# A change to a kernel

A Trainium2 kernel in raw Bass. Each change is traced through the code before it is run; then its result is given, and at the end why.

## The inputs

From the reference program:

~~~python
kernel_name = 'mk_cond_resid_d4_seqx_r4_b0f486'
~~~

The reference program's inputs, by name, type and shape:

~~~text
x: float32 [4, 512, 256]
cond_1024: float32 [4, 256]
L0_cond_w_q: float32 [256, 256]
L0_cond_b_q: float32 [256]
L0_cond_w_k: float32 [256, 256]
L0_cond_b_k: float32 [256]
L0_cond_w_v: float32 [256, 256]
L0_cond_b_v: float32 [256]
L0_cond_w_o: float32 [256, 256]
L0_cond_b_o: float32 [256]
L0_cond_w_f1: float32 [256, 1024]
L0_cond_b_f1: float32 [1024]
L0_cond_w_f2: float32 [1024, 256]
L0_cond_b_f2: float32 [256]
L0_cond_w_ada: float32 [256, 1536]
L0_cond_b_ada: float32 [1536]
L1_cond_W_z: float32 [256, 256]
L1_cond_U_z: float32 [256, 256]
L1_cond_C_z: float32 [256, 256]
L1_cond_b_z: float32 [256]
L1_cond_W_r: float32 [256, 256]
L1_cond_U_r: float32 [256, 256]
L1_cond_C_r: float32 [256, 256]
L1_cond_b_r: float32 [256]
L1_cond_W: float32 [256, 256]
L1_cond_U: float32 [256, 256]
L1_cond_C: float32 [256, 256]
L1_cond_b: float32 [256]
L2_cond_W_router: float32 [8, 512]
L2_cond_router_bias: float32 [8]
L2_cond_s_w1: float32 [2, 512, 256]
L2_cond_s_w3: float32 [2, 512, 256]
L2_cond_s_w2: float32 [2, 256, 512]
L2_cond_r_w1: float32 [8, 256, 256]
L2_cond_r_w2: float32 [8, 256, 256]
L3_cond_gate_w: float32 [768, 4]
L3_cond_gate_b: float32 [4]
L3_cond_time_w: float32 [256, 8]
L3_cond_time_b: float32 [8]
L3_cond_ew1: float32 [4, 256, 1024]
L3_cond_eb1: float32 [4, 1024]
L3_cond_ew2: float32 [4, 1024, 256]
L3_cond_eb2: float32 [4, 256]
L3_cond_sw1: float32 [256, 1024]
L3_cond_sb1: float32 [1024]
L3_cond_sw2: float32 [1024, 256]
L3_cond_sb2: float32 [256]
~~~

## The kernel

This version passes the check below. Parts that the changes do not touch are left out, as marked.

~~~python
import math
from contextlib import ExitStack
import concourse.bass as bass
from concourse import mybir
import numpy as np
ALU = mybir.AluOpType
ACT = mybir.ActivationFunctionType
AX = mybir.AxisListType
F32 = mybir.dt.float32
F32R = mybir.dt.float32r
BF16 = mybir.dt.bfloat16
F16 = mybir.dt.float16
I32 = mybir.dt.int32
P = 128
B, S, D = 4, 512, 256
NT = S // P
H = 16
HD = D // H
FF = 1024
EPS = 1e-7
EPS2 = EPS * EPS
MAX_TANH = float(np.float32(1.0 - 1e-5))
ATANH_MAX = float(np.arctanh(np.float64(np.float32(1.0 - 1e-5))))
# ... lines 24 to 33 stand in the diff
N_SHARED, N_ROUTED = 2, 8
HID_S, HID_R = 512, 256
PRODUCTS = ((0, 0), (0, 1), (1, 0))
WN = 2 * FF + FF // P * D
L2_SHAPES = ((N_SHARED, 2, HID_S), (N_SHARED, 2, HID_S), (N_SHARED, HID_S // P, D), (N_ROUTED, 2, HID_R), (N_ROUTED, HID_R // P, D))
L2_COLS = sum(e * k * n for e, k, n in L2_SHAPES)
def piece_of(w, at, n):
    return w[0][:, at:at + n] if at < WN else w[1][:, at - WN:at - WN + n]
def parts_of(w, n):
    at = sum(e * k * c for e, k, c in L2_SHAPES[:n])
    e, k, c = L2_SHAPES[n]
    return piece_of(w, at, e * k * c).rearrange("p (e k c) -> p e k c", e=e, k=k)
def vector_columns(dve, step, ready, done, at):
    count = {"step": 0, "ready": 0, "done": 0}
    def link(ins):
        count["step"] += 1
        ins.then_inc(step, 1)
        dve.wait_ge(step, at("step", count["step"]))
    def ask(ins):
        count["ready"] += 1
        ins.then_inc(ready, 1)
        dve.wait_ge(ready, at("ready", count["ready"]))
    def answered():
        count["done"] += 1
        dve.wait_ge(done, at("done", count["done"]))
    def newton(y, v, t):
        answered()
        link(dve.tensor_tensor(t, y, y, ALU.mult))
        link(dve.scalar_tensor_tensor(t, t, -0.5, v, ALU.mult, ALU.mult))
        link(dve.scalar_tensor_tensor(y, t, 1.5, y, ALU.add, ALU.mult))
    def clamp(ss, root, out, t):
        ask(dve.tensor_scalar(ss, ss, EPS2, None, ALU.max))
        newton(root, ss, t)
        link(dve.tensor_scalar(out, root, ATANH_MAX, 1.0, ALU.mult, ALU.min))
    return link, ask, answered, newton, clamp, count
def scalar_columns(act, step, ready, done, at):
    count = {"step": 0, "ready": 0}
    def arrive():
        count["ready"] += 1
        act.wait_ge(ready, at("ready", count["ready"]))
    def rsqrt(dst, src, tmp):
        arrive()
        count["step"] += 1
        act.activation(tmp, src, ACT.Ln).then_inc(step, 1)
        act.wait_ge(step, at("step", count["step"]))
        act.activation(dst, tmp, ACT.Exp, scale=-0.5).then_inc(done, 1)
    return arrive, rsqrt, count
def norm_columns(dve, columns, c, BS, MV):
    link, ask, answered, newton, _clamp, _count = columns
# ... lines 83 to 120 left out
def project_to_heads(nc, x, cond_t, w_qkv, b_qkv, w_ada, b_ada, ada, X, QKV, HF, C, ident):
    W = B * NT
    with ExitStack() as ctx:
        def sb(name, shape, dt=F32):
            return ctx.enter_context(nc.sbuf_tensor(name, shape, dt))
        def sem(name):
            return ctx.enter_context(nc.semaphore(name))
# ... lines 128 to 133 left out
        UT = sb("u_t", [P, NT, 2, P])
        SQ = sb("squares_qkv", [P, 2, 3 * D])
# ... lines 136 to 138 left out
        SSH = sb("head_ss", [P, W, 3 * H])
        HR = sb("head_rsqrt", [P, W, 3 * H])
        HT = sb("head_tmp", [P, W, 3 * H])
        LT = sb("log_tmp", [P, W, 3 * H])
        T3 = sb("qkv_cols", [P, 4, 3 * W])
        JKA = sb("junk_act", [P, D])
        PS = ctx.enter_context(nc.psum_tensor("ps_qkv", [P, 8, 512], F32))
        loads, cond_in = sem("loads"), sem("cond_in")
        cond_ready, ada_mm, ada_done = sem("cond_ready"), sem("ada_mm"), sem("ada_done")
        dve_step, act_step, cols_ready, cols_done = sem("dve_step"), sem("act_step"), sem("cols_ready"), sem("cols_done")
# ... lines 149 to 153 left out
        def c(n):
            return C[:, n, :]
        def at(kind, n):
            return n
        def parts(j):
            return ((0, 512, 2 + 2 * (j % 2)), (512, 768, 3 + 2 * (j % 2)))
        with nc.Block() as block:
# ... lines 161 to 201 left out
            def _(act):
                act.preload_act_table_set("natural_log_exp_and_others")
                arrive, rsqrt, count = scalar_columns(act, act_step, cols_ready, cols_done, at)
                norm_scalars(act, arrive, rsqrt, cols_done, c)
                act.sem_inc(raw_copied, 1)
                for i in range(B):
# ... lines 208 to 215 left out
                    for j in range(NT):
                        act.wait_ge(qkv_mm, i * NT + j + 1)
                        for a, z, bk in parts(j):
                            ins = act.activation(flat_qkv[:, bass.ds(i * NT + j, 1), a:z], PS[:, bk:bk + 1, 0:z - a], ACT.Copy)
# ... lines 220 to 229 left out
            def _(dve):
# ... lines 231 to 235 left out
                link, ask, answered, newton, clamp, count = columns
                for n in range(W):
                    ins = dve.bn_stats(BS[:, n, :], X[:, n, :])
# ... lines 239 to 250 left out
                for m in (1, 4):
                    dve.tensor_scalar(ada[:, :, m, :], ada[:, :, m, :], 1.0, None, ALU.add).then_inc(cond_ready, 1)
                dve.wait_ge(cond_ready, 3)
                for i in range(B):
                    for j in range(NT):
                        tile = bass.ds(i * NT + j, 1)
                        u = U[:, j:j + 1, :]
                        dve.scalar_tensor_tensor(u, X[:, tile, :], MV[:, 0, tile], ada[:, bass.ds(i, 1), 1, :],
                                                 ALU.subtract, ALU.mult).then_inc(centred, 1)
                    for j in range(NT):
                        tile = bass.ds(i * NT + j, 1)
                        u = U[:, j:j + 1, :]
                        dve.wait_ge(centred, i * NT + j + 1)
                        dve.scalar_tensor_tensor(u, u, C[:, 18, tile], ada[:, bass.ds(i, 1), 0, :],
# ... lines 265 to 267 left out
                clamp(c(7), c(8), c(19), c(16))
                def sum_squares(i, j):
                    dve.wait_ge(qkv_sq, i * NT + j + 1)
                    dve.tensor_reduce(SSH[:, bass.ds(i * NT + j, 1), :].rearrange("p a h -> p (a h)"),
                                      SQ[:, j % 2, :].rearrange("p (h d) -> p h d", d=HD), AX.X, ALU.add).then_inc(sq_summed, 1)
                for i in range(B):
                    for j in range(NT):
                        tile = bass.ds(i * NT + j, 1)
                        dve.wait_ge(raw_copied, i * NT + j + 2)
                        dve.scalar_tensor_tensor(flat_qkv[:, tile, :], flat_qkv[:, tile, :], C[:, 19, tile],
                                                 bias_qkv[:].unsqueeze(1), ALU.mult, ALU.add).then_inc(qkv_out, 1)
# ... lines 279 to 281 left out
                dve.wait_ge(sq_summed, W + 1)
                def by_head(t):
                    return t[:].rearrange("p n (t h) -> p (n t) h", h=H)
                link(dve.tensor_reduce(T3[:, 0, :], by_head(SSH), AX.X, ALU.add))
                ask(dve.tensor_scalar(T3[:, 0, :], T3[:, 0, :], EPS2, None, ALU.max))
                ask(dve.tensor_scalar(SSH[:], SSH[:], EPS2, None, ALU.max))
                newton(T3[:, 1, :], T3[:, 0, :], T3[:, 2, :])
                link(dve.tensor_scalar(T3[:, 1, :], T3[:, 1, :], ATANH_MAX, 1.0, ALU.mult, ALU.min))
                link(dve.tensor_scalar(T3[:, 1, :], T3[:, 1, :], TO_HEADS, None, ALU.mult))
# ... lines 291 to 297 stand in the diff
        def sem(name):
            return ctx.enter_context(nc.semaphore(name))
# ... lines 300 to 317 stand in the diff
        HT = sb("o_tmp", [P, NT, H])
# ... lines 319 to 588 stand in the diff
        def sb(name, shape, dt=F32):
            return ctx.enter_context(nc.sbuf_tensor(name, shape, dt))
        def sem(name):
            return ctx.enter_context(nc.semaphore(name))
        W1 = [sb(f"w_f1_{n}", [P, 2, FF], F32R) for n in ("high", "low")]
        W2 = [sb(f"w_f2_{n}", [P, FF // P, D], F32R) for n in ("high", "low")]
        bias_f1 = sb("bias_f1", [P, FF])
        bias_f2 = sb("bias_f2", [P, D])
        X1 = sb("x1", [P, W, D])
        X2 = sb("x2", [P, NT, D])
        U = XU
        US = sb("u_clamped", [P, NT, D])
        UT = [sb(f"u_ff_t_{n}", [P, NT, 2, P], F32R) for n in ("high", "low")]
# ... lines 602 to 606 left out
        BS = sb("bn_ff", [P, W, 6])
        MV = sb("mean_var_ff", [P, 2, W])
        JKA = sb("junk_act_ff", [P, FF])
        JKV = sb("junk_dve_ff", [P, NT, D])
        PS = ctx.enter_context(nc.psum_tensor("ps_ff", [P, 8, 512], F32))
        loads = sem("loads_ff")
        dve_step, act_step, cols_ready, cols_done = sem("dve_step_f"), sem("act_step_f"), sem("cols_ready_f"), sem("cols_done_f")
        gained, dotted, scaled, moved, counted = (
            sem("gained"), sem("dotted"), sem("scaled"), sem("moved"), sem("counted"))
# ... lines 616 to 622 left out
        def c(n):
            return C[:, n, :]
        def at(kind, n):
            return n
        def bank(n, a=0, z=512):
            return PS[:, n, a:z]
        with nc.Block() as block:
            @block.sync
            def _(sp):
                for dst, src in ((F1, w_f1), (F2, w_f2)):
                    sp.dma_start(dst, src.rearrange("(k p) n -> p k n", p=P)).then_inc(loads, 16)
                for dst, src in ((bias_f1, b_f1), (bias_f2, b_f2)):
# ... lines 635 to 637 left out
            def _(pe):
# ... lines 639 to 683 left out
            def _(act):
                act.preload_act_table_set("natural_log_exp_and_others")
                arrive, rsqrt, count = scalar_columns(act, act_step, cols_ready, cols_done, at)
                def squares(i, j, rows, column, before):
                    act.wait_ge(squared, i * NT + j + before + 1)
                    act.activation(JKA[:, 0:rows.shape[-1]], rows, ACT.Square,
                                   accum_out=C[:, column, bass.ds(i * NT + j, 1)]).then_inc(squared, 1)
# ... lines 691 to 748 left out
            def _(dve):
# ... lines 750 to 752 left out
                def mobius(r, A, src, gain, squared_before):
# ... lines 754 to 759 left out
                    else:
                        for i in range(B):
# ... lines 762 to 765 left out
                            for j in range(NT):
                                tile = bass.ds(i * NT + j, 1)
                                dve.wait_ge(gained, i * NT + j + 1)
                                dve.scalar_tensor_tensor(JKV[:, j:j + 1, :], src[:, tile, :], 1.0, A[:, tile, :], ALU.mult, ALU.mult,
                                                         accum_out=C[:, 16, tile]).then_inc(dotted, 1)
# ... lines 771 to 821 left out
                for i in range(B):
# ... lines 823 to 827 left out
                    def add_bias(j):
                        dve.wait_ge(h_mm, i * NT + j + 1)
                        for n in range(2):
                            dve.tensor_tensor(HB[:, j, n * 512:n * 512 + 512], bank(2 * (j % 2) + n),
                                              bias_f1[:, n * 512:n * 512 + 512], ALU.add).then_inc(h_out, 1)
                    def copy_out(j):
                        dve.wait_ge(ff_mm, i * NT + j + 1)
                        dve.tensor_copy(FO[:, bass.ds(i * NT + j, 1), :], PS[:, j:j + 1, 0:D]).then_inc(ff_copied, 1)
                    for j in range(NT - 1):
                        add_bias(j)
                    for j in range(NT):
                        dve.wait_ge(h_high, i * NT + j + 1)
                        dve.tensor_tensor(HTR[1][:, j % 2, :], PS[:, 4:6, :].rearrange("p a b -> p (a b)"),
                                          HTR[0][:, j % 2, :].bitcast(F32), ALU.subtract).then_inc(h_low, 1)
                        if j == 0:
                            add_bias(NT - 1)
# ... lines 844 to 846 left out
                    dve.wait_ge(squared, (i + 1) * NT + 2 * W + 1)
                clamp(c(7), c(8), c(19), c(16))
                dve.wait_ge(ff_copied, W + 1)
                for i in range(B):
                    for j in range(NT):
                        tile = bass.ds(i * NT + j, 1)
                        dve.scalar_tensor_tensor(FO[:, tile, :], FO[:, tile, :], C[:, 19, tile], bias_f2[:].unsqueeze(1),
# ... lines 854 to 856 left out
                for i in range(B):
                    def add_input(j):
                        dve.wait_ge(moved, i * NT + j + W + 1)
                        dve.tensor_tensor(X2[:, j:j + 1, :], X2[:, j:j + 1, :], X[:, bass.ds(i * NT + j, 1), :], ALU.add).then_inc(x_out, 1)
# ... lines 861 to 867 left out
            def _(pool):
                for n, (w, (high, low)) in enumerate(((F1, W1), (F2, W2))):
                    pool.wait_ge(w_high, n + 1)
                    pool.tensor_tensor(low[:], w, high[:].bitcast(F32), ALU.subtract).then_inc(w_low, 1)
def hyperbolic_block(nc, x, cond_t, w_qkv, b_qkv, w_o, b_o, w_f1, b_f1, w_f2, b_f2, w_ada, b_ada, XT, ident, ident_bf):
    with ExitStack() as held:
        def sb(name, shape):
            return held.enter_context(nc.sbuf_tensor(name, shape, F32))
        X = sb("x_tokens", [P, B * NT, D])
        ada = sb("ada", [P, B, 6, D])
        C = sb("cols", [P, 24, B * NT])
        squared = held.enter_context(nc.semaphore("squared"))
# ... lines 880 to 886 stand in the diff
    NEXT_BLOCKS = L2_COLS // NEXT
    with ExitStack() as ctx:
        def sb(name, shape, dt=F32):
            return ctx.enter_context(nc.sbuf_tensor(name, shape, dt))
        def sem(name):
            return ctx.enter_context(nc.semaphore(name))
        Wf = sb("w_x_sb", [P, 2, 3 * D])
        Wx = sb("w_x_parts", [P, 3, 2, 3 * D], BF16)
        XP = sb("x_parts", [P, 2, 3, 2, CH * B], BF16)
        XR = sb("x_rest", [P, 2, CH * B])
# ... lines 897 to 918 left out
        WN = sb("next_weights", [P, 2, NEXT // 2])
        PS = ctx.enter_context(nc.psum_tensor("gate_sums", [P, 2, 3, 512], F32))
# ... lines 921 to 934 left out
        N, BODY = 2 * CH, 8 * CH
# ... lines 936 to 940 left out
        with nc.Block() as block:
            @block.sync
            def _(sp):
# ... lines 944 to 956 left out
            def _(pe):
# ... lines 958 to 982 left out
                def share(out, g, value, last=False):
                    parts, part = value
# ... lines 985 to 1000 left out
                for s in range(S):
                    half, t = s // CH % 2, s % CH
# ... lines 1003 to 1062 left out
                def link(ins):
                    count[0] += 1
                    ins.then_inc(prep, 1)
                    dve.wait_ge(prep, count[0])
# ... lines 1067 to 1187 left out
        def sb(name, shape, dt=F32):
            return ctx.enter_context(nc.sbuf_tensor(name, shape, dt))
        def sem(name):
            return ctx.enter_context(nc.semaphore(name))
# ... lines 1192 to 1210 left out
        PS = ctx.enter_context(nc.psum_tensor("ps2", [P, 8, 512], F32))
        OUT, PAIR, GATE = 0, 2, 6
        r_in, x_high, x_split, h_full, h_high = sem("router_in"), sem("x_high_2"), sem("x_split_2"), sem("h_full"), sem("h_high")
        step, rows_ready, logit_mm, scored = sem("router_step"), sem("rows_ready"), sem("logit_mm"), sem("scored")
# ... lines 1215 to 1333 left out
                def link(ins):
                    count[0] += 1
                    ins.then_inc(step, 1)
                    dve.wait_ge(step, count[0])
# ... lines 1338 to 1438 left out
        def sb(name, shape, dt=F32):
            return ctx.enter_context(nc.sbuf_tensor(name, shape, dt))
        def sem(name):
            return ctx.enter_context(nc.semaphore(name))
# ... lines 1443 to 1460 left out
        AT = sb("g_places", [B, TOP_K, NE])
# ... lines 1462 to 1476 left out
        PS = ctx.enter_context(nc.psum_tensor("ps3", [P, 8, 512], F32))
        w_in = [sem("e_weights_0"), sem("e_weights_1")]
        b_in, g_in = sem("e_biases"), sem("g_in")
        step, routed, route_mm, route_act = sem("g_step"), sem("routed"), sem("route_mm"), sem("route_act")
# ... lines 1481 to 1484 left out
        first_mm, activated, h_ready, second_mm, weighted, summed, stored = (
            sem("first_mm3"), sem("activated_s"), sem("hidden_ready3"), sem("second_mm3"), sem("weighted"),
            sem("summed"), sem("stored"))
# ... lines 1488 to 1504 left out
        def tokens(f, b):
            return XT[:, f, 0:XT_COLS].rearrange("p (t b) -> p b t", b=B)[:, b, :]
# ... lines 1507 to 1625 left out
                def link(ins):
                    count[0] += 1
                    ins.then_inc(step, 1)
                    dve.wait_ge(step, count[0])
# ... lines 1630 to 1744 left out
        ident = ctx.enter_context(nc.sbuf_tensor("ident", [P, P], F32))
        ident_bf = ctx.enter_context(nc.sbuf_tensor("ident_bf", [P, P], BF16))
# ... lines 1747 to 1779 left out
        both = np.concatenate([own(prefix + routed), own(prefix + shared)[None]])
# ... lines 1781 to 1807 left out
~~~

## The check

Each version is built for the chip and then run in the instruction-level simulator with its race detector on. The run must end, and the outputs must be finite and agree with the reference within bounds. A version can fail by a data race, a semaphore race, a deadlock, NaN or inf, wrong values, a read of memory that it has not written, or a refusal by the build. The simulator fills memory that was never written with NaN and refuses most reads of bytes that still belong to an earlier tile.

## Change 1, to the kernel above

~~~diff
--- before.py
+++ after.py
@@ -24,10 +24,6 @@
 def beta(a, b):
     return math.exp(math.lgamma(a) + math.lgamma(b) - math.lgamma(a + b))
 TO_HEADS = beta(HD / 2, 0.5) / beta(D / 2, 0.5)
-SLOTS = 8
-Q_SLOTS = ((0, 0, 1, 2), (0, 4, 1, 1), (1, 2, 1, 2), (1, 6, 1, 1), (2, 5, 2, 2))
-K_SLOTS = ((0, 0, 2, 2), (0, 5, 1, 1), (1, 1, 2, 2), (1, 7, 1, 1), (2, 4, 2, 2))
-L0_DVE_STEPS = 18
 CH = 16
 XT_COLS = B * S
 TOP_K = 2
@@ -291,7 +287,8 @@
                 newton(HR[:], SSH[:], HT[:])
                 link(dve.scalar_tensor_tensor(by_head(HF), by_head(HR), ATANH_MAX,
                                               T3[:, 1, :].unsqueeze(2).broadcast_to([P, 3 * W, H]), ALU.mult, ALU.min))
-def attend(nc, w_o, b_o, ada, X, QKV, HF, C, XU, ident, ident_bf, squared):
+def attend(nc, w_o, b_o, ada, X, QKV, HF, C, XU, ident, squared):
+    G = B * 16
     with ExitStack() as ctx:
         def sb(name, shape, dt=F32):
             return ctx.enter_context(nc.sbuf_tensor(name, shape, dt))
@@ -300,18 +297,13 @@
         Wo = sb("w_o_sb", [P, 2, D])
         bias_o = sb("bias_o", [P, D])
         UT = sb("attn_t", [P, NT, 2, P])
-        QS, R1 = (sb(name, [P, 2 * H, HD])[:] for name in ("qk_scaled", "qk_rest"))
-        JKA = sb("junk_attn", [P, D])
-        JKV = sb("junk_dve_attn", [P, 2, D])
-        PT = [sb(f"qk_parts_{n}", [P, 3, 2 * H, HD], BF16) for n in range(2)]
-        ST = sb("qk_stack", [P, 2 * H, SLOTS, HD], BF16)
-        QKT = sb("qk_t", [P, 2 * H, S], BF16)
-        VP = sb("v_ones", [P, NT, H, 32])
+        JKV = sb("junk_dve_attn", [P, 3, D])
+        mask = sb("head_mask", [P, 2])
+        QT = sb("q_t", [P, 2, 2, S])
+        KT = sb("k_t", [P, 2, 2, 2, S])
+        VP = sb("v_ones", [P, 2, NT, H, 32])
         PR = sb("probs", [P, 4, 2, S])
         OT = sb("o_t", [P, 4, S])
-        SQ = PR[:, 1, :, :].rearrange("p c t -> p (c t)").rearrange("p (j d) -> p j d", j=NT)
-        OV = PR[:, 0, :, :].rearrange("p c t -> p (c t)").rearrange("p (j h d) -> p j h d", j=NT, h=H)
-        AT = sb("tangent", [P, NT, D])
         SSH = sb("o_ss", [P, NT, H])
         HR = sb("o_rsqrt", [P, NT, H])
         OF = sb("o_factor", [P, NT, H])
@@ -319,270 +311,323 @@
         LT = sb("o_log", [P, NT, H])
         RS = sb("row_recip", [P, NT, H])
         PS = ctx.enter_context(nc.psum_tensor("ps_attn", [P, 8, 512], F32))
-        loads, v_cleared = sem("loads_o"), sem("v_cleared")
-        cut_step = sem("cut_step")
+        loads, v_cleared, mask_ready = sem("loads_o"), sem("v_cleared"), sem("mask_ready")
         dve_step, act_step, cols_ready, cols_done = sem("dve_step_a"), sem("act_step_a"), sem("cols_ready_a"), sem("cols_done_a")
-        stacked, stack_turned = sem("stacked"), sem("stack_turned")
-        stack_copied_v, stack_copied_a = sem("stack_copied_v"), sem("stack_copied_a")
+        qk_scaled, qk_turned, q_copied, k_copied, v_scaled = (
+            sem("qk_scaled"), sem("qk_turned"), sem("q_copied"), sem("k_copied"), sem("v_scaled"))
         scores_mm, probs_ready, pv_mm = sem("scores_mm"), sem("probs_ready"), sem("pv_mm")
         o_copied, o_turned, o_out, o_sq = sem("o_copied"), sem("o_turned"), sem("o_out"), sem("o_sq")
         attn_in, attn_turned, attn_copied = sem("attn_in"), sem("attn_turned"), sem("attn_copied")
         attn_mm, attn_out, gained, dotted = sem("attn_mm"), sem("attn_out"), sem("gained_a"), sem("dotted_a")
         def bank(n, a=0, z=512):
             return PS[:, n, a:z]
-        def bank_bf(n):
-            return PS[:, n, :].bitcast(BF16)
-        def flat(ap):
-            return ap.rearrange("p a b -> p (a b)")
-        STEPS = {"step": L0_DVE_STEPS, "ready": 2, "done": 2}
+        def dead(i, n):
+            return QKV[:, i * NT:(i + 1) * NT, :, :].rearrange("p n h d -> p (n h d)")[:, n * NT * D:(n + 1) * NT * D]
+        def OV(i, j):
+            return dead(i, 0).rearrange("p (j h d) -> p j h d", j=NT, h=H)[:, j, :, :]
+        def SQ(i, j):
+            return dead(i, 1)[:, j * D:j * D + D]
+        def AT(i, j):
+            return dead(i, 2)[:, j * D:j * D + D]
+        def turned_bank(i, j):
+            return (j, 0) if i == 0 else (7, 0)
+        def narrow_bank(i, j):
+            return (4 + j // 2, j % 2 * D) if i == B - 1 else (7, j % 2 * D)
+        def o_bank(i, j):
+            return j if i == B - 1 else 7
+        def head(hg, r):
+            return hg // 2 * 8 + 2 * r + hg % 2
         with nc.Block() as block:
             @block.sync
             def _(sp):
-                sp.dma_start(Wo[:], w_o.rearrange("(k p) n -> p k n", p=P)).then_inc(loads, 16)
+                rows = w_o.rearrange("(c r e d) n -> r e d c n", c=2, r=4, e=2)
+                for r in range(4):
+                    for e in range(2):
+                        sp.dma_start(Wo[e * 64 + r * HD:e * 64 + r * HD + HD, :, :], rows[r, e]).then_inc(loads, 16)
                 sp.dma_start(bias_o[:], b_o.rearrange("(a n) -> a n", a=1).broadcast_to([P, D])).then_inc(loads, 16)
             @block.tensor
             def _(pe):
-                pe.wait_ge(loads, 32)
-                def turn_stack(i, j):
-                    pe.wait_ge(stacked, i * NT * 10 + (j + 1) * 10)
-                    for g in range(4):
-                        n = j * 4 + g
-                        if n >= 2:
-                            pe.wait_ge((stack_copied_v, stack_copied_a)[n % 2], i * 8 + (n - 2) // 2 + 1)
-                        for h in range(8):
-                            mm = pe.transpose(bank_bf(6 + n % 2)[:, h * P:h * P + P],
-                                              flat(ST[:, g * 8 + h, :, :]), ident_bf[:])
-                        mm.then_inc(stack_turned, 1)
-                def attention(i):
-                    pe.wait_ge(stack_copied_v, i * 8 + 8)
-                    pe.wait_ge(stack_copied_a, i * 8 + 8)
-                    def scores(m):
-                        n, e = m // 2, m % 2
-                        hg, kt = n // 4, n % 4
-                        if m >= 3:
-                            pe.wait_ge(probs_ready, i * 32 + m - 2)
-                        for c in range(2):
-                            h = hg * 4 + e * 2 + c
-                            mm = pe.matmul(bank(2 * (m % 3) + c), QKT[:, H + h, kt * P:kt * P + P], QKT[:, h, :],
-                                           start=True, stop=True)
-                        mm.then_inc(scores_mm, 1)
-                    def weighted(n):
-                        hg, kt = n // 4, n % 4
-                        pe.wait_ge(probs_ready, i * 32 + 2 * n + 2)
-                        if kt == 0 and hg >= 2:
-                            pe.wait_ge(o_copied, i * 4 + hg - 1)
-                        for q in range(4):
-                            mm = pe.matmul(PS[32 * q:32 * q + 32, 6 + hg % 2, :], VP[:, kt, hg * 4 + q, :],
-                                           PR[:, (2 * n + q // 2) % 4, q % 2, :], start=(kt == 0), stop=(kt == 3),
-                                           skip_group_check=True)
-                        mm.then_inc(pv_mm, 1)
-                    for m in range(3):
-                        scores(m)
-                    for n in range(16):
-                        weighted(n)
-                        if 2 * n + 3 < 32:
-                            scores(2 * n + 3)
-                        if 2 * n + 4 < 32:
-                            scores(2 * n + 4)
-                def finish(i, following):
+                pe.wait_ge(loads, 144)
+                def turn_qk(i, j):
+                    pe.wait_ge(qk_scaled, i * NT + j + 1)
+                    if i and j:
+                        pe.wait_ge(q_copied, i * NT + j)
+                        pe.wait_ge(k_copied, i * NT + j)
+                    elif i > 1:
+                        pe.wait_ge(o_out, (i - 1) * NT)
+                    n, _ = turned_bank(i, j)
+                    src = QKV[:, i * NT + j, :, :].rearrange("p h d -> p (h d)")
+                    for a in range(4):
+                        mm = pe.transpose(bank(n, a * P, a * P + P), src[:, a * P:a * P + P], ident[:])
+                    mm.then_inc(qk_turned, 1)
+                def scores(g, half):
+                    i, hg, kt, m = g // 16, g // 4 % 4, g % 4, 2 * g + half
+                    if g % 16 == 0 and half == 0:
+                        pe.wait_ge(q_copied, (i + 1) * NT)
+                        pe.wait_ge(k_copied, (i + 1) * NT)
+                    if m >= 3:
+                        pe.wait_ge(probs_ready, m - 2)
+                    for r in (2 * half, 2 * half + 1):
+                        rows = slice(32 * r, 32 * r + 32)
+                        mm = pe.matmul(bank(2 * (m % 3) + r % 2), KT[rows, i % 2, hg % 2, hg // 2, kt * P:kt * P + P],
+                                       QT[rows, i % 2, hg // 2, :], start=True, stop=True)
+                    mm.then_inc(scores_mm, 1)
+                def weighted(g):
+                    i, hg, kt = g // 16, g // 4 % 4, g % 4
+                    pe.wait_ge(probs_ready, 2 * g + 2)
+                    if g % 16 == 0:
+                        pe.wait_ge(v_scaled, (i + 1) * NT)
+                    if kt == 0 and g:
+                        pe.wait_ge(o_copied, g // 4)
+                    for r in range(4):
+                        mm = pe.matmul(PS[32 * r:32 * r + 32, 6, :], VP[:, i % 2, kt, head(hg, r), :],
+                                       PR[:, (2 * g + r // 2) % 4, r % 2, :], start=(kt == 0), stop=(kt == 3),
+                                       skip_group_check=True)
+                    mm.then_inc(pv_mm, 1)
+                def turn_o(i, j):
                     pe.wait_ge(o_copied, i * 4 + 4)
-                    for j in range(NT):
-                        if j >= 2:
-                            pe.wait_ge(o_out, i * NT + j - 1)
-                        for g in range(4):
-                            mm = pe.transpose(bank(j % 2, g * P, g * P + P), OT[:, g, j * P:j * P + P], ident[:])
-                        mm.then_inc(o_turned, 1)
-                    if following is not None:
-                        for j in range(3):
-                            turn_stack(following, j)
-                    for j in range(NT):
-                        pe.wait_ge(attn_in, i * NT + j + 1)
+                    if i < B - 1:
+                        if j:
+                            pe.wait_ge(o_out, i * NT + j)
+                        elif i:
+                            pe.wait_ge(attn_out, i * NT)
+                    for hg in range(4):
+                        mm = pe.transpose(bank(o_bank(i, j), hg * P, hg * P + P), OT[:, hg, j * P:j * P + P], ident[:])
+                    mm.then_inc(o_turned, 1)
+                def turn_tangent(i, j):
+                    pe.wait_ge(attn_in, i * NT + j + 1)
+                    if i < B - 1:
                         if j >= 2:
                             pe.wait_ge(attn_copied, i * NT + j - 1)
-                        for k in range(2):
-                            mm = pe.transpose(bank(2 + j % 2, k * P, k * P + P), AT[:, j, k * P:k * P + P], ident[:])
-                        mm.then_inc(attn_turned, 1)
-                    for j in range(NT):
-                        pe.wait_ge(attn_copied, i * NT + j + 1)
-                        if j >= 2:
-                            pe.wait_ge(attn_out, i * NT + j - 1)
-                        for k in range(2):
-                            mm = pe.matmul(bank(4 + j % 2, 0, D), UT[:, j, k, :], Wo[:, k, :], start=(k == 0), stop=(k == 1))
-                        mm.then_inc(attn_mm, 1)
-                    if following is not None:
-                        turn_stack(following, 3)
+                        elif i < B - 2:
+                            pe.wait_ge(q_copied, (i + 3) * NT)
+                            pe.wait_ge(k_copied, (i + 3) * NT)
+                        else:
+                            pe.wait_ge(o_out, (i + 1) * NT)
+                    n, a = narrow_bank(i, j)
+                    for k in range(2):
+                        mm = pe.transpose(bank(n, a + k * P, a + k * P + P), AT(i, j)[:, k * P:k * P + P], ident[:])
+                    mm.then_inc(attn_turned, 1)
+                def out_product(i, j):
+                    pe.wait_ge(attn_copied, i * NT + (j + 1 if i == B - 1 else NT))
+                    if i < B - 1 and j >= 2:
+                        pe.wait_ge(attn_out, i * NT + j - 1)
+                    n, a = (j, 0) if i == B - 1 else narrow_bank(i, j)
+                    for k in range(2):
+                        mm = pe.matmul(bank(n, a, a + D), UT[:, j, k, :], Wo[:, k, :], start=(k == 0), stop=(k == 1),
+                                       skip_group_check=True)
+                    mm.then_inc(attn_mm, 1)
+                def between(g):
+                    i, n = g // 16, g % 16
+                    if i and n < 4:
+                        turn_o(i - 1, n)
+                    if i + 1 < B and 4 <= n < 8:
+                        turn_qk(i + 1, n - 4)
+                    if i and n in (10, 11):
+                        for j in (2 * n - 20, 2 * n - 19):
+                            turn_tangent(i - 1, j)
+                    if i and n in (12, 13):
+                        for j in (2 * n - 24, 2 * n - 23):
+                            out_product(i - 1, j)
                 for j in range(NT):
-                    turn_stack(0, j)
-                for i in range(B - 1):
-                    attention(i)
-                    finish(i, i + 1)
-                attention(B - 1)
-                finish(B - 1, None)
+                    turn_qk(0, j)
+                for half in range(2):
+                    scores(0, half)
+                for g in range(G):
+                    if g + 1 < G:
+                        for half in range(2):
+                            scores(g + 1, half)
+                    between(g)
+                    weighted(g)
+                for j in range(NT):
+                    turn_o(B - 1, j)
+                for j in range(NT):
+                    turn_tangent(B - 1, j)
+                for j in range(NT):
+                    out_product(B - 1, j)
             def c(n):
                 return C[:, n, 0:NT]
+            def at(kind, n):
+                return n
             @block.scalar
             def _(act):
                 act.preload_act_table_set("natural_log_exp_and_others")
                 act.sem_inc(squared, 1)
-                def copy_stack(i, j):
-                    for n in (4 * j + 1, 4 * j + 3):
-                        act.wait_ge(stack_turned, i * 16 + n + 1)
-                        g = n % 4
-                        act.activation(QKT[:, g * 8:g * 8 + 8, j * P:j * P + P],
-                                       bank_bf(7).rearrange("p (h t) -> p h t", t=P), ACT.Copy).then_inc(stack_copied_a, 1)
-                def attention(i):
-                    for m in range(32):
-                        act.wait_ge(scores_mm, i * 32 + m + 1)
-                        if m >= 4:
-                            act.wait_ge(pv_mm, i * 16 + m // 2 - 1)
+                arrive, rsqrt, count = scalar_columns(act, act_step, cols_ready, cols_done, at)
+                def square_o(i, j):
+                    act.wait_ge(o_out, i * NT + j + 1)
+                    act.activation(SQ(i, j), OV(i, j).rearrange("p h d -> p (h d)"), ACT.Square).then_inc(o_sq, 1)
+                for j in range(NT):
+                    act.wait_ge(qk_turned, j + 1)
+                    act.activation(QT[:, 0, :, j * P:j * P + P], bank(j, 0, D).rearrange("p (c t) -> p c t", c=2), ACT.Copy
+                                   ).then_inc(q_copied, 1)
+                for g in range(G):
+                    i, n = g // 16, g % 16
+                    for m in (2 * g, 2 * g + 1):
+                        act.wait_ge(scores_mm, m + 1)
+                        if g >= 2:
+                            act.wait_ge(pv_mm, g - 1)
                         act.activation(PR[:, m % 4, :, :], PS[:, 2 * (m % 3):2 * (m % 3) + 2, :], ACT.Exp,
                                        scale=1.0 / math.sqrt(HD)).then_inc(probs_ready, 1)
-                def finish(i, following):
-                    arrive, rsqrt, count = scalar_columns(act, act_step, cols_ready, cols_done, lambda kind, n: i * 2 + n)
-                    for j in range(NT):
-                        act.wait_ge(o_out, i * NT + j + 1)
-                        act.activation(SQ[:, j, :], flat(OV[:, j, :, :]), ACT.Square).then_inc(o_sq, 1)
-                    if following is not None:
-                        copy_stack(following, 0)
-                    rsqrt(HR[:], SSH[:], LT[:])
-                    if following is not None:
-                        copy_stack(following, 1)
-                    rsqrt(c(1), c(0), c(20))
-                    if following is not None:
-                        copy_stack(following, 2)
-                    for j in range(NT):
-                        act.wait_ge(attn_turned, i * NT + j + 1)
-                        act.activation(flat(UT[:, j, :, :]), bank(2 + j % 2, 0, D), ACT.Copy).then_inc(attn_copied, 1)
-                    for j in range(NT):
-                        act.wait_ge(attn_out, i * NT + j + 1)
-                        act.wait_ge(squared, i * NT + j + 1)
-                        act.activation(JKA[:].unsqueeze(1), XU[:, bass.ds(i * NT + j, 1), :], ACT.Square,
-                                       accum_out=C[:, 9, bass.ds(i * NT + j, 1)]).then_inc(squared, 1)
-                    if following is not None:
-                        copy_stack(following, 3)
+                    if i and 1 <= n < 5:
+                        square_o(i - 1, n - 1)
+                    if i and n == 6:
+                        rsqrt(HR[:], SSH[:], LT[:])
+                    if i and n == 8:
+                        rsqrt(c(1), c(0), c(20))
                 for j in range(NT):
-                    copy_stack(0, j)
-                for i in range(B - 1):
-                    attention(i)
-                    finish(i, i + 1)
-                attention(B - 1)
-                finish(B - 1, None)
+                    square_o(B - 1, j)
+                rsqrt(HR[:], SSH[:], LT[:])
+                rsqrt(c(1), c(0), c(20))
+                for j in range(NT):
+                    act.wait_ge(attn_turned, (B - 1) * NT + j + 1)
+                    n, a = narrow_bank(B - 1, j)
+                    act.activation(UT[:, j, :, :].rearrange("p k t -> p (k t)"), bank(n, a, a + D), ACT.Copy).then_inc(attn_copied, 1)
             @block.vector
             def _(dve):
-                dve.memset(VP[:], 0.0).then_inc(v_cleared, 1)
-                dve.wait_ge(v_cleared, 1)
-                dve.memset(VP[:, :, :, HD:HD + 1], 1.0).then_inc(v_cleared, 1)
-                dve.wait_ge(v_cleared, 2)
-                dve.wait_ge(loads, 32)
-                def tokens(i, j, a, z):
-                    return QKV[:, bass.ds(i * NT + j, 1), a:z, :].rearrange("p a h d -> p (a h) d")
-                def heads(i, j, a, z):
-                    return HF[:, bass.ds(i * NT + j, 1), a:z].rearrange("p a h -> p (a h)").unsqueeze(2).broadcast_to([P, z - a, HD])
-                def copy_stack(i, j):
-                    for n in (4 * j, 4 * j + 2):
-                        dve.wait_ge(stack_turned, i * 16 + n + 1)
-                        g = n % 4
-                        dve.tensor_copy(QKT[:, g * 8:g * 8 + 8, j * P:j * P + P],
-                                        bank_bf(6).rearrange("p (h t) -> p h t", t=P)).then_inc(stack_copied_v, 1)
-                def cut_parts(i, j):
-                    def cut(n, ins):
-                        ins.then_inc(cut_step, 1)
-                        dve.wait_ge(cut_step, i * NT * 5 + j * 5 + n + 1)
-                    p1, p2, p3 = (PT[j % 2][:, n, :, :] for n in range(3))
-                    cut(0, dve.tensor_tensor(QS, tokens(i, j, 0, 2 * H), heads(i, j, 0, 2 * H), ALU.mult))
-                    cut(1, dve.tensor_copy(p1, QS))
-                    cut(2, dve.tensor_tensor(R1, QS, p1, ALU.subtract))
-                    cut(3, dve.tensor_copy(p2, R1))
-                    cut(4, dve.tensor_tensor(p3, R1, p2, ALU.subtract))
-                def fill_stack(i, j, first=False):
-                    if not first:
-                        dve.wait_ge(stack_turned, i * 16 + j * 4)
-                    for half, copies in ((0, Q_SLOTS), (1, K_SLOTS)):
-                        hs = slice(half * H, half * H + H)
-                        for part, first, slot_step, n in copies:
-                            dst = ST[:, hs, first:first + slot_step * (n - 1) + 1:slot_step, :]
-                            src = PT[j % 2][:, part, hs, :].unsqueeze(2).broadcast_to([P, H, n, HD])
-                            dve.tensor_copy(dst, src).then_inc(stacked, 1)
+                link, ask, answered, newton, clamp, count = vector_columns(dve, dve_step, cols_ready, cols_done, at)
+                def scale_qk(i, j):
+                    qk = QKV[:, i * NT + j, 0:2 * H, :]
+                    dve.tensor_tensor(qk, qk, HF[:, i * NT + j, 0:2 * H].unsqueeze(2).broadcast_to([P, 2 * H, HD]),
+                                      ALU.mult).then_inc(qk_scaled, 1)
                 def scale_v(i, j):
-                    dve.tensor_tensor(VP[:, j, :, 0:HD], tokens(i, j, 2 * H, 3 * H), heads(i, j, 2 * H, 3 * H), ALU.mult)
-                def attention(i, following):
-                    if following is not None:
-                        cut_parts(following, 0)
-                        fill_stack(following, 0)
-                        cut_parts(following, 1)
-                        cut_parts(following, 2)
-                    for g in range(4):
-                        dve.wait_ge(pv_mm, i * 16 + 4 * g + 4)
-                        dve.tensor_copy(OT[:, g, :], bank(6 + g % 2)).then_inc(o_copied, 1)
-                def finish(i, following):
-                    link, ask, answered, newton, clamp, count = vector_columns(
-                        dve, dve_step, cols_ready, cols_done, lambda kind, n: i * STEPS[kind] + n)
-                    def sum_o(j):
-                        dve.wait_ge(o_sq, i * NT + j + 1)
-                        return dve.tensor_reduce(SSH[:, j, :], SQ[:, j, :].rearrange("p (h d) -> p h d", d=HD), AX.X, ALU.add)
-                    for j in range(NT):
-                        dve.wait_ge(o_turned, i * NT + j + 1)
-                        o = bank(j % 2).rearrange("p (h d) -> p h d", d=32)
-                        link(dve.reciprocal(RS[:, j, :].unsqueeze(2), o[:, :, HD:HD + 1]))
-                        dve.tensor_tensor(OV[:, j, :, :], o[:, :, 0:HD], RS[:, j, :].unsqueeze(2).broadcast_to([P, H, HD]),
-                                          ALU.mult).then_inc(o_out, 1)
-                        if j:
-                            sum_o(j - 1)
-                    link(sum_o(NT - 1))
+                    dve.tensor_tensor(VP[:, i % 2, j, :, 0:HD], QKV[:, i * NT + j, 2 * H:3 * H, :],
+                                      HF[:, i * NT + j, 2 * H:3 * H].unsqueeze(2).broadcast_to([P, H, HD]), ALU.mult).then_inc(v_scaled, 1)
+                def copy_k(i, j):
+                    dve.wait_ge(qk_turned, i * NT + j + 1)
+                    n, _ = turned_bank(i, j)
+                    for e in range(2):
+                        ins = dve.tensor_scalar(KT[:, i % 2, e, :, j * P:j * P + P], bank(n, D, 2 * D).rearrange("p (c t) -> p c t", c=2),
+                                                mask[:, e:e + 1], None, ALU.mult)
+                    ins.then_inc(k_copied, 1)
+                def copy_q(i, j):
+                    dve.tensor_copy(QT[:, i % 2, :, j * P:j * P + P], bank(7, 0, D).rearrange("p (c t) -> p c t", c=2)).then_inc(q_copied, 1)
+                def copy_o(n):
+                    dve.wait_ge(pv_mm, 4 * n + 4)
+                    dve.tensor_copy(OT[:, n % 4, :], bank(6)).then_inc(o_copied, 1)
+                def divide_o(i, j):
+                    dve.wait_ge(o_turned, i * NT + j + 1)
+                    o = bank(o_bank(i, j)).rearrange("p (h d) -> p h d", d=32)
+                    link(dve.reciprocal(RS[:, j, :].unsqueeze(2), o[:, :, HD:HD + 1]))
+                    dve.tensor_tensor(OV(i, j), o[:, :, 0:HD], RS[:, j, :].unsqueeze(2).broadcast_to([P, H, HD]),
+                                      ALU.mult).then_inc(o_out, 1)
+                def sum_o(i, j):
+                    dve.wait_ge(o_sq, i * NT + j + 1)
+                    return dve.tensor_reduce(SSH[:, j, :], SQ(i, j).rearrange("p (h d) -> p h d", d=HD), AX.X, ALU.add)
+                def ask_heads(i):
+                    link(sum_o(i, NT - 1))
                     ask(dve.tensor_scalar(SSH[:], SSH[:], EPS2, None, ALU.max))
-                    if following is not None:
-                        for j in range(NT):
-                            scale_v(following, j)
-                        copy_stack(following, 0)
-                        fill_stack(following, 1)
-                        cut_parts(following, 3)
+                def ask_rows():
                     newton(HR[:], SSH[:], HT[:])
                     link(dve.tensor_scalar(OF[:], HR[:], ATANH_MAX, 1.0, ALU.mult, ALU.min))
                     link(dve.tensor_tensor(HT[:], OF[:], OF[:], ALU.mult))
                     link(dve.tensor_tensor(HT[:], HT[:], SSH[:], ALU.mult))
                     link(dve.tensor_reduce(c(0), HT[:], AX.X, ALU.add))
                     ask(dve.tensor_scalar(c(0), c(0), 1.0 / TO_HEADS ** 2, EPS2, ALU.mult, ALU.max))
-                    if following is not None:
-                        copy_stack(following, 1)
-                        fill_stack(following, 2)
+                def tangents(i):
                     newton(c(1), c(0), c(16))
                     link(dve.tensor_scalar(c(2), c(1), ATANH_MAX, 1.0, ALU.mult, ALU.min))
                     link(dve.tensor_scalar(c(2), c(2), 1.0 / TO_HEADS, None, ALU.mult))
                     link(dve.tensor_tensor(OF[:], OF[:], c(2).unsqueeze(2).broadcast_to([P, NT, H]), ALU.mult))
                     for j in range(NT):
-                        dve.tensor_tensor(AT[:, j, :].rearrange("p (h d) -> p h d", d=HD), OV[:, j, :, :],
+                        dve.tensor_tensor(AT(i, j).rearrange("p (h d) -> p h d", d=HD), OV(i, j),
                                           OF[:, j, :].unsqueeze(2).broadcast_to([P, H, HD]), ALU.mult).then_inc(attn_in, 1)
-                    if following is not None:
-                        copy_stack(following, 2)
-                        fill_stack(following, 3)
-                    for j in range(NT):
-                        dve.wait_ge(attn_mm, i * NT + j + 1)
-                        dve.tensor_tensor(XU[:, bass.ds(i * NT + j, 1), :], PS[:, 4 + j % 2:5 + j % 2, 0:D],
-                                          bias_o[:].unsqueeze(1), ALU.add).then_inc(attn_out, 1)
-                    if following is not None:
-                        copy_stack(following, 3)
-                    for j in range(NT):
-                        tile = bass.ds(i * NT + j, 1)
-                        dve.wait_ge(squared, i * NT + j + 2)
-                        dve.tensor_tensor(XU[:, tile, :], XU[:, tile, :], ada[:, bass.ds(i, 1), 2, :], ALU.mult).then_inc(gained, 1)
-                    for j in range(NT):
-                        tile = bass.ds(i * NT + j, 1)
-                        dve.wait_ge(gained, i * NT + j + 1)
-                        for n, (other, column) in enumerate(((X, 23), (XU, 11))):
-                            dve.scalar_tensor_tensor(JKV[:, n:n + 1, :], other[:, tile, :], 1.0, XU[:, tile, :], ALU.mult, ALU.mult,
-                                                     accum_out=C[:, column, tile]).then_inc(dotted, 1)
-                        dve.wait_ge(dotted, (i * NT + j + 1) * 2)
-                    assert count == STEPS, count
+                def copy_tangent(i, j):
+                    dve.wait_ge(attn_turned, i * NT + j + 1)
+                    n, a = narrow_bank(i, j)
+                    dve.tensor_copy(UT[:, j, :, :].rearrange("p k t -> p (k t)"), bank(n, a, a + D)).then_inc(attn_copied, 1)
+                def add_bias(i, j):
+                    dve.wait_ge(attn_mm, i * NT + j + 1)
+                    n, a = (j, 0) if i == B - 1 else narrow_bank(i, j)
+                    dve.tensor_tensor(XU[:, i * NT + j, :], bank(n, a, a + D), bias_o[:], ALU.add).then_inc(attn_out, 1)
+                def square_rows(i, j):
+                    tile = i * NT + j
+                    dve.wait_ge(attn_out, tile + 1)
+                    dve.wait_ge(squared, tile + 1)
+                    dve.scalar_tensor_tensor(JKV[:, 2, :], XU[:, tile, :], 1.0, XU[:, tile, :], ALU.mult, ALU.mult,
+                                             accum_out=C[:, 9, tile:tile + 1]).then_inc(squared, 1)
+                def gain(i, j):
+                    tile = i * NT + j
+                    dve.wait_ge(squared, tile + 2)
+                    dve.tensor_tensor(XU[:, tile, :], XU[:, tile, :], ada[:, i, 2, :], ALU.mult).then_inc(gained, 1)
+                def dots(i, j):
+                    tile = i * NT + j
+                    dve.wait_ge(gained, tile + 1)
+                    if tile:
+                        dve.wait_ge(dotted, 2 * tile)
+                    for n, (other, column) in enumerate(((X, 23), (XU, 11))):
+                        dve.scalar_tensor_tensor(JKV[:, n, :], other[:, tile, :], 1.0, XU[:, tile, :], ALU.mult, ALU.mult,
+                                                 accum_out=C[:, column, tile:tile + 1]).then_inc(dotted, 1)
+                dve.memset(VP[:], 0.0).then_inc(v_cleared, 1)
+                dve.tensor_reduce(mask[:, 0:1], ident[:].rearrange("p (g e d) -> p e g d", e=2, d=HD)[:, 0, :, :], AX.XY, ALU.add
+                                  ).then_inc(mask_ready, 1)
+                dve.wait_ge(v_cleared, 1)
+                for half in range(2):
+                    ins = dve.memset(VP[:, half, :, :, HD:HD + 1], 1.0)
+                ins.then_inc(v_cleared, 1)
+                dve.wait_ge(mask_ready, 1)
+                dve.tensor_scalar(mask[:, 1:2], mask[:, 0:1], -1.0, 1.0, ALU.mult, ALU.add).then_inc(mask_ready, 1)
+                dve.wait_ge(v_cleared, 2)
+                dve.wait_ge(mask_ready, 2)
+                dve.wait_ge(loads, 144)
                 for j in range(NT):
-                    cut_parts(0, j)
+                    scale_qk(0, j)
+                    if j:
+                        copy_k(0, j - 1)
+                copy_k(0, NT - 1)
+                for j in range(NT):
                     scale_v(0, j)
-                    fill_stack(0, j, first=(j == 0))
-                    copy_stack(0, j)
-                for i in range(B - 1):
-                    attention(i, i + 1)
-                    finish(i, i + 1)
-                attention(B - 1, None)
-                finish(B - 1, None)
+                for g in range(G):
+                    i, n = g // 16, g % 16
+                    if g and n % 4 == 0:
+                        copy_o(g // 4 - 1)
+                    if i and n < 4:
+                        divide_o(i - 1, n)
+                    if i + 1 < B and n < 4:
+                        scale_qk(i + 1, n)
+                    if i and 2 <= n < 5:
+                        sum_o(i - 1, n - 2)
+                    if i and n == 5:
+                        ask_heads(i - 1)
+                    if i + 1 < B and 4 <= n < 8:
+                        copy_k(i + 1, n - 4)
+                        copy_q(i + 1, n - 4)
+                        scale_v(i + 1, n - 4)
+                    if i and n == 7:
+                        ask_rows()
+                    if i and n == 9:
+                        tangents(i - 1)
+                    if i and n in (10, 11):
+                        for j in (2 * n - 20, 2 * n - 19):
+                            copy_tangent(i - 1, j)
+                    if i and n in (12, 13):
+                        for j in (2 * n - 24, 2 * n - 23):
+                            add_bias(i - 1, j)
+                        for j in (2 * n - 24, 2 * n - 23):
+                            square_rows(i - 1, j)
+                    if i and n == 14:
+                        for j in range(NT):
+                            gain(i - 1, j)
+                        dots(i - 1, 0)
+                    if i and n == 15:
+                        for j in range(1, NT):
+                            dots(i - 1, j)
+                i = B - 1
+                copy_o(G // 4 - 1)
+                for j in range(NT):
+                    divide_o(i, j)
+                    if j:
+                        sum_o(i, j - 1)
+                ask_heads(i)
+                ask_rows()
+                tangents(i)
+                for j in range(NT):
+                    add_bias(i, j)
+                    square_rows(i, j)
+                for j in range(NT):
+                    gain(i, j)
+                for j in range(NT):
+                    dots(i, j)
 def feed_forward(nc, w_f1, b_f1, w_f2, b_f2, ada, X, C, XU, XT, ident, squared):
     W = B * NT
     with ExitStack() as ctx:
@@ -880,7 +925,7 @@
         XU = XT[:].rearrange("p k n -> p (k n)")[:, 0:B * NT * D].rearrange("p (n d) -> p n d", d=D)
         with nc.sbuf_tensor("qkv", [P, B * NT, 3 * H, HD], F32) as QKV, nc.sbuf_tensor("head_factor", [P, B * NT, 3 * H], F32) as HF:
             project_to_heads(nc, x, cond_t, w_qkv, b_qkv, w_ada, b_ada, ada, X, QKV, HF, C, ident)
-            attend(nc, w_o, b_o, ada, X, QKV, HF, C, XU, ident, ident_bf, squared)
+            attend(nc, w_o, b_o, ada, X, QKV, HF, C, XU, ident, squared)
         feed_forward(nc, w_f1, b_f1, w_f2, b_f2, ada, X, C, XU, XT, ident, squared)
 def gru(nc, w_x, u_h, c_v, b_v, cond_t, XT, ident_bf, w_next, next_parts, ident):
     NEXT = 1024
~~~

### Trace

1. Hunks in order.
 - Constants: `SLOTS`, `Q_SLOTS`, `K_SLOTS` and `L0_DVE_STEPS` go.
 - Signature: `ident_bf` is dropped and `G = B * 16` = 64 added.
 - Buffers: the bf16 stack and parts go. `mask`, fp32 `QT`, `KT`, a doubled `VP` and a third row of `JKV` arrive. `OV`, `SQ` and `AT` become slices of `QKV`.
 - Semaphores: the stack ones are replaced by `mask_ready`, `qk_scaled`, `qk_turned`, `q_copied`, `k_copied` and `v_scaled`.
 - DMA: `Wo` is loaded in eight pieces.
 - PE, ACT and DVE: one pipeline over g = 0..63, with the previous image's tail interleaved. PSUM banks 0-5 hold scores, 6 the weighted sum, 7 the odd work.
 - Call site: one argument fewer.

2. Is there space? Removed: QS and R1 4 KiB, JKA 1, PT 6, ST 8, QKT 32, AT 4. Added: QT 8, KT 16, VP 8 more, JKV 1 more. The total shrinks by about 22 KiB per partition.

3. Do the load counts agree? Eight `Wo` pieces and one bias give 9*16 = 144, and both PE and DVE wait for 144. `rows[r, e]` is [16, 2, 256], as is `Wo[e*64+r*16 : +16]`. The full total leaves no partial-completion question.

4. Is the head order consistent? In transposed q and k, partition p of chunk c belongs to head c*8 + p//16. Rows 32r..32r+31 hold heads c*8+2r and c*8+2r+1. `mask[:, 0]` sums the identity over columns with e = 0, so it is 1 on even 16-blocks; column 1 is its complement. Zeroing the other head in KT leaves head c*8+2r+e, with c = hg//2 and e = hg%2, which equals `head(hg, r)`. After `turn_o`, column h' = hg*4+r lands at hg*64+r*16+d, so chunk hg//2, partition e*64+r*16+d. `Wo` holds row c*128+r*32+e*16+d exactly there. The values match. Row starts 0/32/64/96 are legal tile positions, and the two row tiles of a half go to different banks through `r % 2`.

5. Prologue. `turn_qk(0, j)` writes bank j; ACT copies columns 0:256 and DVE columns 256:512. `scores(0, 0)` waits `q_copied` 4 and `k_copied` 4 before overwriting banks 0 and 1. That closes the byte hazards. ACT and DVE may however read bank j at the same time, both woken by `qk_turned` j+1. The Trainium skill's PSUM page counts even two readers of one bank and quadrant as a collision on silicon. The bytes are disjoint and neither access writes; this stays open for the last step.

6. Scores and probabilities. m = 3 waits `probs_ready` 1, freeing banks 0 and 1; m = 127 waits 125, covering m = 124 on the same banks. ACT at g = 2 waits `pv_mm` 1, so slot 0 of `PR` is free; at g = 63 it waits 62. `weighted(4)` waits `o_copied` 1, and DVE gives that at its g = 4 after `pv_mm` 4. Progress holds.

7. Image change, g = 16. PE at g = 15 waited `q_copied` 8 and `k_copied` 8, from DVE trips 4..7. `turn_o(0, 0)` waits `o_copied` 4, which DVE gives after `pv_mm` 16. `divide_o(0, 0)` follows; `turn_o(0, 1)` at g = 17 waits `o_out` 1. At g = 20 `turn_qk(2, 0)` waits `o_out` 4 and `qk_scaled` 9, supplied at DVE g = 16. `copy_q(2, 0)` then overwrites half 0 of `QT`; its wait, `qk_turned` 9, follows `scores(15)` in PE order. `VP` half 0 is free after `pv_mm` 16.

8. Does reuse of `QKV` destroy live data? `OV(0, 0)` lies in tile 0. `turn_qk(0)` ended through `qk_turned`, and `scale_v(0)` through `v_scaled`, PE, `pv_mm`, DVE. ACT writes `SQ` only after `o_out`, which carries that chain. `AT` is the last third and is written after both. Block bounds 0:1024, 1024:2048 and 2048:3072 fit 4*768 = 3072.

9. Column exchange. ACT squares at n = 1..4; DVE sums j = 0..2 at n = 2..4 and j = 3 at n = 5, then asks. ACT answers at n = 6, DVE uses it at n = 7 and asks again, ACT answers at n = 8, `tangents` runs at n = 9. Ready and done total 8 for four images, with `at` returning n cumulatively. No cycle appears. `OV` read by `tangents` is ordered through `o_sq`.

10. Bank 7 afterwards. `turn_tangent(0, 0)` waits `q_copied` and `k_copied` 12. j = 2 waits `attn_copied` 1. `out_product(0, 0)` waits `attn_copied` 4, j = 2 waits `attn_out` 1, and `turn_o(1, 0)` waits `attn_out` 4. Image 2's tangent waits `o_out` 12. Bytes are always ordered. Yet `turn_tangent(0, 1)` may write columns 256:512 while DVE reads 0:256 of the same bank, and `out_product` does likewise: step 5's question again, now with a writer. Completed groups lose nothing when `start` clears bits.

11. Can different increments meet one wait? `q_copied` comes from ACT for 1..4, then DVE; DVE's fifth needs `qk_turned` 5, issued after PE waited for 4. `attn_copied` changes from DVE to ACT after 12, and ACT's first needs `attn_turned` 13, after `out_product(2)` waited 12. `squared` starts at 1 by ACT, and DVE adds only after `squared` 1. It ends at 17, as before.

12. Epilogue. `turn_o(3, j)` uses bank j; `weighted(63)` waited `probs_ready` 128, so ACT has left banks 0-5. Tangents go to halves of banks 4 and 5. `out_product(3, j)` enters bank j after `attn_copied` 13+j, which follows `divide_o`. DVE waits `attn_mm` 13+j and square, gain and dots follow their semaphores: tile 15 waits `dotted` 30. The last `dotted` increments have no explicit wait. Later readers of `C` stand in another `nc.Block`; the lines at that boundary are not all printed.

13. Weighing. Values, counts, bytes and progress all close. The riskiest new access is the write into one half of bank 7 while DVE reads the other. Its same-byte reuse is closed by `pe.wait_ge(attn_copied, i * NT + j - 1)`, but bank-level sharing is not. If the detector judges whole banks, B comes first, already in the prologue; if it judges overlapping bytes, nothing remains. The forecast leans to a pass, with B the main alternative.

Verdict before the run: it passes the check (chance of passing: 62 in 100).

### Result

The version failed with a data race.

~~~text
PsumBankConflict: PSUM bank conflict (core 0): Activation READ(ps_attn) and the earlier DVE READ(ps_attn) both use PSUM bank 0, partitions 0-31, and nothing orders them: the earlier instruction is DVE instruction #160 and engine Activation is only synchronized with DVE instructions through #157.
Prior Instruction I-2304 : DVE TensorScalarPtr out=[dt.float32@k_t_set+1024:[[4096, 128], [512, 2], [1, 128]]] in=[dt.float32@ps_attn_set+256:[[4096, 128], [1, 256]], dt.float32@head_mask_set+1:[[2, 128], [1, 1]]] op0=AluOpType.mult reverse0=False op1=AluOpType.bypass reverse1=False apply_transpose=False is_tensor_scalar_addr=False is_scalar_tensor_tensor=False is_tensor_tensor_scan=False negate_second_output=False  update:S[k_copied]++1
Current Instruction I-1829 : ACT Activation wait:S[qk_turned]>=1 out=[dt.float32@q_t_set:[[2048, 128], [512, 2], [1, 128]]] in=[dt.float32@ps_attn_set:[[4096, 128], [1, 256]], 0, 1, 0] func=ActivationFunctionType.Copy  update:S[q_copied]++1
Prior Instruction Traceback:
  File 
~~~

## Trying a fix

Step 5 found it and left it open: I-1829 reads bank 0 columns 0:256, I-2304 reads 256:512, and disjoint bytes do not excuse them. Step 10's half-bank sharing, and image 3's tangents in banks 4 and 5, are the same slip. Each needs bank-wide ordering or separate banks.

~~~diff
--- before.py
+++ after.py
@@ -333,5 +333,5 @@
             return (j, 0) if i == 0 else (7, 0)
         def narrow_bank(i, j):
-            return (4 + j // 2, j % 2 * D) if i == B - 1 else (7, j % 2 * D)
+            return (4 + j, 0) if i == B - 1 else (7, j % 2 * D)
         def o_bank(i, j):
             return j if i == B - 1 else 7
@@ -398,6 +398,6 @@
                     pe.wait_ge(attn_in, i * NT + j + 1)
                     if i < B - 1:
-                        if j >= 2:
-                            pe.wait_ge(attn_copied, i * NT + j - 1)
+                        if j:
+                            pe.wait_ge(attn_copied, i * NT + j)
                         elif i < B - 2:
                             pe.wait_ge(q_copied, (i + 3) * NT)
@@ -411,6 +411,6 @@
                 def out_product(i, j):
                     pe.wait_ge(attn_copied, i * NT + (j + 1 if i == B - 1 else NT))
-                    if i < B - 1 and j >= 2:
-                        pe.wait_ge(attn_out, i * NT + j - 1)
+                    if i < B - 1 and j:
+                        pe.wait_ge(attn_out, i * NT + j)
                     n, a = (j, 0) if i == B - 1 else narrow_bank(i, j)
                     for k in range(2):
@@ -496,4 +496,6 @@
                 def copy_k(i, j):
                     dve.wait_ge(qk_turned, i * NT + j + 1)
+                    if i == 0:
+                        dve.wait_ge(q_copied, j + 1)
                     n, _ = turned_bank(i, j)
                     for e in range(2):
~~~

In the prologue DVE reads bank j only after ACT. In bank 7 each later PE write waits for the preceding DVE read. Image 3's tangents get banks 4 to 7, all free once `o_copied` reaches 16. The awaited increments precede anything that depends on the new waits, so no cycle appears. A hidden fault remains possible, for instance the unawaited last `dotted` increments at the block boundary. Chance of passing: 80 in 100.

The patched version passed the check.

The pass confirms the four edits together; none was run alone, and the patched version was not run on a chip. They order the accesses of different engines to the shared banks and give each of the last tangents its own bank. Given up are the overlap of ACT's and DVE's copies out of one prologue bank, and of PE's write with DVE's read in the halves of bank 7; ACT may still copy from one prologue bank while DVE copies from an earlier one. The prologue had another place to mend: banks 4 to 7 are idle then and could take the K halves.

## Why change 1 failed

Deciding rule, from the message and the Trainium skill's PSUM page: unordered accesses by two engines to one bank and quadrant conflict, reads at disjoint columns included.

Before the change, separate banks protected these lines: DVE copied even stacks from `bank_bf(6)` and ACT odd stacks from `bank_bf(7)`. Tangents alternated between banks 2 and 3, and output products between 4 and 5.

A chip would be harmed too if the reads overlap in time: the page records `PSUM_COLLISION` and wrong data for colliding reads.

The trace in hindsight. Step 5 found the exact pair, then left it open because "The bytes are disjoint and neither access writes". It had already cited the page that counts two readers. Step 13 made the verdict depend on whether the detector judges bytes or banks, although the check lists data races and the page's rule is bank by quadrant. The prologue showed both engines released by `qk_turned` with no cross wait. That settled it.

Step 10 saw the same question in bank 7, with PE writing one half while DVE reads the other. Its j = 2 waits also leave DVE's j = 1 read uncovered. The failing run stopped before any such pair was reported; the patched version orders them.

Step 12 put the last tangents in "halves of banks 4 and 5" without asking the question there: PE can write tangent 1 into bank 4 while ACT reads tangent 0, since `turn_tangent` has no copy wait for the last image. Step 13 says itself that bank-level sharing is not closed, and still leaned to a pass.

To carry over. When a change lets two engines touch one PSUM bank, order every pair of their accesses that share a quadrant of it, read against read included, or give them separate banks; disjoint columns close nothing.
